# A change to a kernel

A Trainium2 kernel in raw Bass. Each change is traced through the code before it is run; then its result is given, and at the end why.

## The inputs

From the reference program:

~~~python
kernel_name = 'mk_adj_preln_d2_adj_r2_e0e623'
~~~

The reference program's inputs, by name, type and shape:

~~~text
x: float32 [3327, 256]
adj: float32 [3327, 3327]
L0_gnn_W_sa: float32 [256, 256]
L0_gnn_a_sa: float32 [1, 512]
L0_gnn_W_gcnb: float32 [256, 256]
L0_gnn_b_gcnb: float32 [256]
L0_gnn_Wa: float32 [1, 512]
L0_gnn_ba: float32 [1]
L0_gnn_Wb: float32 [1, 512]
L0_gnn_bb: float32 [1]
L1_gnn_weight: float32 [256, 256]
L1_gnn_bias: float32 [256]
L1_gnn_node_w: float32 [256, 1]
L1_gnn_edge_w: float32 [256, 256]
~~~

## The kernel

This version passes the check below. Parts that the changes do not touch are left out, as marked.

~~~python
from contextlib import ExitStack
import concourse.bass as bass
from concourse import mybir
from concourse.alu_op_type import AluOpType as ALU
ACT = mybir.ActivationFunctionType
F32, F16, BF16, U32, I32 = mybir.dt.float32, mybir.dt.float16, mybir.dt.bfloat16, mybir.dt.uint32, mybir.dt.int32
X, XY = mybir.AxisListType.X, mybir.AxisListType.XY
P = 128
BANK = 512
H_SCALE = 16.0
W_TOP = 64.0
OUT_SCALE = 1.0 / 16.0
UNSCALE = 1.0 / (H_SCALE * W_TOP * OUT_SCALE)
G_SCALE = 1024.0
MASKED = 1.0e30
# ... lines 16 to 24 left out
def build(nc, x, adj, W_sa, a_sa, W_gcnb, b_gcnb, Wa, ba, Wb, bb, weight, bias, node_w, edge_w, out):
    N, D = x.shape
    KC = D // P
    T = -(-N // P)
    NP = T * P
    TAIL = N - (T - 1) * P
    assert D == 256 and T % 2 == 0 and 0 < TAIL < P
    CHUNKS = [(c, min(BANK, NP - c)) for c in range(0, NP, BANK)]
    NCH = len(CHUNKS)
    CV = D + 2
    BPB = BANK // P
    GROUPS_T = [(g, min(2 * BPB, T - g)) for g in range(0, T, 2 * BPB)]
# ... lines 37 to 44 stand in the diff
    SB = 4
    assert PAIRS % 2 == 1 and PAIRS > 2 * SB
    with ExitStack() as ctx:
        def sb(name, shape, dt=F32):
            return ctx.enter_context(nc.sbuf_tensor(name, shape, dt))
        def sem(name):
            return ctx.enter_context(nc.semaphore(name))
        xres = sb("xres", [P, T, D])
        ident = sb("ident", [P, P])
# ... lines 54 to 65 left out
        rstd = sb("rstd", [P, T])
        tmp_t = sb("tmp_t", [P, T])
        tmp_n = sb("tmp_n", [P, T])
        shift = sb("shift", [P, T])
# ... lines 70 to 74 left out
        nodes = sb("nodes", [P, T])
# ... lines 76 to 89 left out
        hn = [slb[:, 0:RB * D].rearrange("p (b d) -> p b d", b=RB),
# ... lines 91 to 102 left out
        raw = [adjt[:, :, :].bitcast(F16).rearrange("p b n -> p (b n)"), wide[:, 0:2 * NP]]
        mask_all = [m.bitcast(BF16) for m in raw]
        masks = [m.rearrange("p (u m i) -> p m u i", u=2, i=P) for m in mask_all]
        scores = [m[:, :, :].rearrange("p b n -> p (b n)").rearrange("p (m u i) -> p m u i", u=2, i=P)
                  for m in (chain, adjr)]
        ehl16 = ehl[:, :, :].bitcast(F16)
        num = ehl16.rearrange("p b (q t i) -> p b q t i", q=2, i=P)
        rows_t = ehl16.rearrange("p q (k n) -> p q k n", k=KC)
        chain_t = chain[:, :, :].rearrange("p b (t i) -> p b t i", i=P)
        run_max = slb[:, 0:BANK]
# ... lines 113 to 115 left out
        smr = chain[0:6, 1, :]
        def col(n):
            return cvec[:, n:n + 1]
        srmin, nmx, nmx_all, gbias, zmax, zmax_all, zsum, zsum_all, zinv, l1scale, lnb, fac, lowest = map(col, range(13))
        adj_turned = nc.dram_tensor("adj_turned", [T, P, NP], F16, kind="Internal").ap()
        sl_row = nc.dram_tensor("sl_row", [1, NP], F32, kind="Internal").ap()
        tb = [ctx.enter_context(nc.psum_tensor(f"turn{k}", [P, BANK], F32)) for k in range(4)]
        acc_a = [ctx.enter_context(nc.psum_tensor(f"acc_a{b}", [P, BANK], F32)) for b in range(2)]
        acc_b = [ctx.enter_context(nc.psum_tensor(f"acc_b{b}", [P, BANK], F32)) for b in range(2)]
        sc_bank, mx_bank, bc_bank = tb, acc_a[0], acc_a[1]
        edge_bank = [[acc_a[0], acc_a[1]], [tb[2], tb[3]]]
        y_bank, v_bank = tb, acc_a + acc_b
        tb16 = [bank[:, :].bitcast(F16) for bank in tb]
        pad_zero = sem("pad_zero")
        x_loaded = [sem(f"x_loaded{n}") for n in range(len(X_PARTS))]
        cast_ok = sem("cast_ok")
        w_pow2 = sem("w_pow2")
        w_loaded, b_loaded = sem("w_loaded"), sem("b_loaded")
        adj_ready = [sem(f"adj_ready{b}") for b in range(2)]
        adj_pad = sem("adj_pad")
        ident_ok = sem("ident_ok")
        pool_sum = sem("pool_sum")
        u_ok = sem("u_ok")
# ... lines 139 to 145 stand in the diff
        rows_lo = sem("rows_lo")
        small_done = sem("small_done")
        nmx_ok = sem("nmx_ok")
        g_ok = sem("g_ok")
        cols_ok = sem("cols_ok")
        gcol_ok = sem("gcol_ok")
        small_mm, small_out = sem("small_mm"), sem("small_out")
        sl_stored = sem("sl_stored")
        slb_ok = sem("slb_ok")
# ... lines 155 to 177 left out
        supp_hi = sem("supp_hi")
        supp_lo = sem("supp_lo")
        z_ok = sem("z_ok")
# ... lines 181 to 184 left out
        adj_saved = [sem(f"adj_saved{b}") for b in range(2)]
        raw_loaded = [sem(f"raw_loaded{b}") for b in range(2)]
        mb_ok = sem("mb_ok")
        sc_mm = sem("sc_mm")
        scan_ok = sem("scan_ok")
        mx_ok = sem("mx_ok")
        mxt_mm = sem("mxt_mm")
        negm_ok = sem("negm_ok")
        bc_mm = sem("bc_mm")
# ... lines 194 to 200 stand in the diff
        o_ok = sem("o_ok")
        stored = sem("stored")
        vec_mark, pool_mark = sem("vec_mark"), sem("pool_mark")
        adj_rows = adj[:, :]
        def split_product(pe, psum, parts_l, parts_r, start=True, stop=True):
            n = len(parts_l[0])
            for i, (a, c) in enumerate((a, c) for k in range(n) for a, c in
                                       ((parts_l[0][k], parts_r[0][k]), (parts_l[0][k], parts_r[1][k]),
                                        (parts_l[1][k], parts_r[0][k]))):
# ... lines 210 to 213 left out
        def blocks(k):
            return range(k * BPB, min((k + 1) * BPB, T))
        block = ctx.enter_context(nc.Block())
        @block.sync
        def _(sp):
# ... lines 219 to 221 left out
            for n, (t, m) in enumerate(X_PARTS):
                m = min(m, T - 1 - t)
                sp.dma_start(xres[:, t:t + m, :],
                             x[t * P:(t + m) * P, :].rearrange("(t p) d -> p t d", p=P)).then_inc(x_loaded[n], 16)
            sp.wait_ge(pad_zero, 1)
            sp.dma_start(xres[0:TAIL, T - 1, :], x[body:N, :]).then_inc(x_loaded[-1], 16)
            sp.wait_ge(w_loaded, 16 * W_LOADS)
            def load(t, b, rows=P):
                sp.dma_start(adjr[0:rows, b, 0:N], adj_rows[bass.ds(t * P, rows), :]).then_inc(adj_ready[b], 16)
            def save(t, b):
                sp.wait_ge(turn_out, NG * (t + 1))
                sp.dma_start(adj_turned[bass.ds(t, 1), :, :].squeeze(),
# ... lines 234 to 238 left out
            sp.wait_ge(small_out, NCH)
            sp.dma_start(sl_row[:, :], smr[5:6, :]).then_inc(sl_stored, 16)
# ... lines 241 to 244 left out
            with sp.Fori(0, T - 7, 2) as t0:
                for b in range(2):
                    save(t0 + b, b)
                    sp.wait_ge(cast_ok, t0 + b + 3)
                    load(t0 + b + 4, b)
# ... lines 250 to 257 left out
            def load_raw(q, par):
                sp.dma_start(raw[par].rearrange("p (u n) -> p u n", u=2),
                             adj_turned[bass.ds(2 * q, 2), :, :].rearrange("u p n -> p u n")).then_inc(raw_loaded[par], 16)
# ... lines 261 to 265 left out
            sp.wait_ge(edge_mm, KC * NCH)
            load_raw(1, 1)
            with sp.Fori(2, PAIRS - 2, 2) as q0:
                for par in range(2):
                    sp.wait_ge(scan_ok, PAIRS * (q0 + par - 1))
                    load_raw(q0 + par, par)
            sp.wait_ge(scan_ok, PAIRS * (PAIRS - 2))
            load_raw(PAIRS - 1, 0)
        @block.gpsimd
        def _(pool):
# ... lines 276 to 283 left out
            nc.gpsimd.partition_all_reduce(amax_all[:, :], amax[:, :], P, bass.bass_isa.ReduceOp.max).then_inc(pool_sum, 1)
# ... lines 285 to 289 left out
            for n, (c, w) in enumerate(SPLITS):
                nc.gpsimd.tensor_scalar(whi[:, :, c:c + w], wall[:, :, c:c + w], 1.0, 0.0, ALU.mult, ALU.add).then_inc(w_hi, 1)
                pool.wait_ge(w_hi, n + 1)
                nc.gpsimd.tensor_tensor(wlo[:, :, c:c + w], wall[:, :, c:c + w], whi[:, :, c:c + w],
                                        ALU.subtract).then_inc(w_split, 1)
            def cast(t, b, first=False):
# ... lines 296 to 299 left out
                nc.gpsimd.tensor_scalar(adj16[:, :], adjr[:, b, :], 1.0, 0.0, ALU.mult, ALU.add).then_inc(cast_ok, 1)
# ... lines 301 to 303 left out
            nc.gpsimd.partition_all_reduce(nmx_all, nmx, P, bass.bass_isa.ReduceOp.max).then_inc(pool_sum, 1)
            def low(t, b, first):
                pool.wait_ge(num_hi, t + 1)
                if not first:
                    pool.wait_ge(v_done, t - 1)
                nc.gpsimd.tensor_tensor(num[:, b, 1], chain_t[:, b], num[:, b, 0], ALU.subtract).then_inc(num_lo, 1)
            cast(1, 1)
            low(0, 0, True)
            cast(2, 0)
            low(1, 1, True)
            cast(3, 1)
            with pool.Fori(2, T - 3, 2) as t0:
                for b in range(2):
                    low(t0 + b, b, False)
# ... lines 318 to 323 stand in the diff
            pool.wait_ge(zmax_in, 1)
            nc.gpsimd.partition_all_reduce(zmax_all, zmax, P, bass.bass_isa.ReduceOp.max).then_inc(pool_sum, 1)
            pool.wait_ge(zexp_ok, 1)
            nc.gpsimd.partition_all_reduce(zsum_all, zsum, P, bass.bass_isa.ReduceOp.add).then_inc(pool_sum, 1)
# ... lines 328 to 339 stand in the diff
                          allow_slow_non_contiguous=True).then_inc(w_loaded, 16)
            for q in range(2):
                for n, g in enumerate((Wa, Wb)):
                    act.dma_start(wall[:, :, SM + 2 * q + n:SM + 2 * q + n + 1],
                                  g[0:1, q * D:(q + 1) * D].rearrange("o (k p) -> p k o", p=P),
                                  allow_slow_non_contiguous=True).then_inc(w_loaded, 16)
                act.dma_start(arow[:, q, :], a_sa[0, q * D:(q + 1) * D].partition_broadcast(P)).then_inc(w_loaded, 16)
            act.dma_start(bg[:, :], b_gcnb.partition_broadcast(P)).then_inc(b_loaded, 16)
# ... lines 348 to 374 stand in the diff
                                     scale=OUT_SCALE).then_inc(y_hi_ok, 1)
            with act.Fori(0, T // RB * RB - RB + 1, RB) as t0:
                for b in range(RB):
                    y_high(t0 + b, b)
            for t in range(T // RB * RB, T):
                y_high(t, t % RB)
            act.wait_ge(g_ok, 1)
            nc.scalar.activation(gcol[:, :], sm[:, :, 4], ACT.Exp, bias=gbias, scale=-0.01).then_inc(gcol_ok, 1)
            nc.scalar.activation(eps_col[:, :], sm[:, :, 5], ACT.Exp, bias=gbias, scale=0.01).then_inc(gcol_ok, 1)
            act.wait_ge(gcol_ok, 3)
            def v_high(t, b):
                act.wait_ge(v_mm, t + 1)
                nc.scalar.activation(v_hi[:, bass.ds(t, 1), 0:D].squeeze(), v_bank[b][:, 0:D], ACT.Copy,
                                     scale=tmp_t[:, bass.ds(t, 1)]).then_inc(v_hi_ok, 1)
            def gate_tanh(t, b):
                act.wait_ge(gate_in, t + 1)
                nc.scalar.activation(tg[:, b, :], gates[:, b, :], ACT.Tanh, scale=0.5).then_inc(gate_out, 1)
            def mix_tanh(t, b):
                act.wait_ge(mix_in, t + 1)
                nc.scalar.activation(act_out[:, b, :], mix[:, b, :], ACT.Tanh, scale=0.5).then_inc(mix_out, 1)
            def expo(t, b):
                act.wait_ge(relu_ok, t + 1)
                nc.scalar.activation(chain[:, b, :], chain[:, b, :], ACT.Exp, scale=-0.99).then_inc(exp_ok, 1)
            def turned(t, b, g, early=False):
# ... lines 399 to 404 left out
                nc.scalar.activation(adj_t[:, b, m:m + n].rearrange("p t i -> p (t i)"), tb16[g][:, 0:n * P],
                                     ACT.Copy).then_inc(turn_out, 1)
            def numer_high(t, b, early=False):
# ... lines 408 to 410 left out
                nc.scalar.activation(num[:, b, 0], chain_t[:, b], ACT.Copy).then_inc(num_hi, 1)
# ... lines 412 to 415 left out
            def v_highs(start, end):
                with act.Fori(start, end - RB + 1, RB) as t0:
                    for b in range(RB):
                        v_high(t0 + b, b)
# ... lines 420 to 429 left out
            with act.Fori(2, T - 1, 2) as t0:
                for b in range(2):
                    t = t0 + b
                    gate_tanh(t - 2, b)
                    expo(t, b)
                    turned(t, b, 0)
                    turned(t, b, 1)
                    mix_tanh(t - 2, b)
                    turned(t, b, 2)
                    turned(t, b, 3)
# ... lines 440 to 470 stand in the diff
                    act.wait_ge(edge_mm, KC * k + m + 1)
                    nc.scalar.activation(eh_t[0][:, m, bass.ds(c, w)], edge_bank[par][m][:, 0:w], ACT.Copy,
                                         scale=OUT_SCALE).then_inc(edge_hi, 1)
            with act.Fori(0, NCH - 2, 2) as k0:
                for par in range(2):
                    edge_high(k0 + par, (k0 + par) * BANK, BANK, par)
            edge_high(NCH - 1, *CHUNKS[-1], 0)
            act.wait_ge(zneg_ok, 1)
            nc.scalar.activation(nodes[:, :], nodes[:, :], ACT.Exp, bias=zmax_all, accum_out=zsum).then_inc(zexp_ok, 1)
            def make_mask(q, par):
                act.wait_ge(raw_loaded[par], 8 * (q - par) + 16)
                nc.scalar.activation(mask_all[par], raw[par], ACT.Identity, bias=lowest, scale=MASKED).then_inc(mb_ok, 1)
            def numer(t, u, par, first=False):
# ... lines 484 to 486 left out
                nc.scalar.activation(num[:, u, 0], scores[par][:, :, u, :], ACT.Exp, bias=lnb,
                                     scale=l1scale).then_inc(p_hi, 1)
                act.wait_ge(p_hi, t + 1)
                nc.scalar.activation(scores[par][:, :, u, :], scores[par][:, :, u, :], ACT.Exp, bias=lnb,
                                     scale=l1scale).then_inc(expd, 1)
            def store(t):
                act.wait_ge(o_ok, t + 1)
                act.dma_start(out[bass.ds(t * P, P), :], xres[:, bass.ds(t, 1), :].squeeze()).then_inc(stored, 16)
            def pair(p, par, first=False, masks_left=True):
                numer(2 * p, 0, par, first)
                if masks_left:
                    make_mask(p + 2, par)
                if not first:
                    store(2 * p - 2)
# ... lines 501 to 508 stand in the diff
                    pair(p0 + n, 1 - n)
            pair(PAIRS - 2, 1, masks_left=False)
            pair(PAIRS - 1, 0, masks_left=False)
            store(T - 2)
            act.wait_ge(o_ok, T)
            act.dma_start(out[(T - 1) * P:N, :], xres[0:TAIL, T - 1, :]).then_inc(stored, 16)
            act.wait_ge(stored, 16 * T)
        @block.vector
        def _(vec):
# ... lines 518 to 526 left out
            v.memset(xres[96:P, T - 1, :], 0.0).then_inc(pad_zero, 1)
            step(v.memset(lnb, LN_EXP_SCALE))
            step(v.memset(lowest, -MASKED))
            step(v.memset(wall[:, :, WCOLS - 1:WCOLS], 0.0))
            def x_stats(n):
                t, m = X_PARTS[n]
                vec.wait_ge(x_loaded[n], 16 if n + 1 < len(X_PARTS) else 32)
                for b in range(m):
                    v.bn_stats(stats[:, t + b, :], xres[:, t + b, :]).then_inc(st_ok, 1)
# ... lines 536 to 538 left out
            for k in range(KC):
                for q, c in ((1, U_R), (0, U_L)):
                    v.tensor_tensor_reduce(out=scrap[:, q], in0=wall[:, k, SA:SA + D], in1=arow[:, q, :], scale=1.0,
                                           scalar=0.0, op0=ALU.mult, op1=ALU.add, accum_out=wall[:, k, c:c + 1]).then_inc(u_ok, 1)
# ... lines 543 to 548 left out
            def norm_steps(a, z):
                st = stats[:, a:z, :]
                me, te, va, rs, sh = (m[:, a:z] for m in (mean, tmp_n, var, rstd, shift))
                free(v.tensor_tensor(me, st[:, :, 1], st[:, :, 4], ALU.add))
                free(v.tensor_tensor(va, st[:, :, 2], st[:, :, 5], ALU.add))
                step(v.tensor_tensor(te, st[:, :, 1], st[:, :, 4], ALU.subtract))
                yield
                free(v.tensor_scalar(va, va, 1.0 / D, EPS_LN, ALU.mult, ALU.add))
                step(v.scalar_tensor_tensor(out=te, in0=te, scalar=0.25, in1=te, op0=ALU.mult, op1=ALU.mult))
                step(v.tensor_tensor(va, va, te, ALU.add))
                yield
                step(v.tensor_scalar(rs.bitcast(I32), va.bitcast(I32), -0.5, RSQRT_BITS, ALU.mult, ALU.add))
                for scale in (1.0, 1.0, H_SCALE):
                    step(v.scalar_tensor_tensor(out=te, in0=rs, scalar=-0.5 * scale, in1=rs, op0=ALU.mult, op1=ALU.mult))
                    yield
                    step(v.tensor_tensor(te, te, va, ALU.mult))
# ... lines 565 to 574 stand in the diff
                                       in0=tb[b][:, 0:D].rearrange("p (k n) -> p k n", k=KC), scalar=0.0,
                                       in1=rows_t[:, 0, :, bass.ds(t * P, P)], op0=ALU.max,
# ... lines 577 to 582 stand in the diff
            step(v.reciprocal(wscale[:, :], pow2[:, :]))
            step(v.tensor_scalar(wscale[:, :], wscale[:, :], W_TOP, None, ALU.mult))
            v.nop().then_inc(w_pow2, 1)
# ... lines 586 to 604 stand in the diff
            step(v.tensor_scalar(nmx, srmin, -1.0, None, ALU.mult))
            v.nop().then_inc(nmx_ok, 1)
            def y_low(t, b):
                vec.wait_ge(y_hi_ok, t + 1)
                v.scalar_tensor_tensor(out=y_lo[:, bass.ds(t, 1), 0:D].squeeze(), in0=y_bank[b][:, 0:D],
                                       scalar=OUT_SCALE, in1=y_hi[:, bass.ds(t, 1), 0:D].squeeze(),
                                       op0=ALU.mult, op1=ALU.subtract).then_inc(y_lo_ok, 1)
            with vec.Fori(0, T // RB * RB - RB + 1, RB) as t0:
                for b in range(RB):
                    y_low(t0 + b, b)
# ... lines 615 to 618 left out
            v.nop().then_inc(g_ok, 1)
# ... lines 620 to 622 left out
            step(v.tensor_tensor(y_lo[:, :, D:D + 2], sm[:, :, 0:2], y_hi[:, :, D:D + 2], ALU.subtract))
            v.nop().then_inc(cols_ok, 1)
            vec.wait_ge(gcol_ok, 2)
            step(v.tensor_scalar(tmp_t[:, :], gcol[:, :], OUT_SCALE, None, ALU.mult))
            v.nop().then_inc(gcol_ok, 1)
            def sums(t, b):
                v.tensor_tensor(chain_t[:, b], slb[:, bass.ds(t * P, P)].unsqueeze(1).broadcast_to([P, T, P]),
                                srt[:, :].unsqueeze(2).broadcast_to([P, T, P]), ALU.add).then_inc(sum_ok, 1)
# ... lines 631 to 633 left out
            def v_low(t, b):
                vec.wait_ge(v_hi_ok, t + 1)
                v.scalar_tensor_tensor(out=v_lo[:, bass.ds(t, 1), 0:D].squeeze(), in0=v_bank[b][:, 0:D],
                                       scalar=tmp_t[:, bass.ds(t, 1)], in1=v_hi[:, bass.ds(t, 1), 0:D].squeeze(),
                                       op0=ALU.mult, op1=ALU.subtract).then_inc(v_lo_ok, 1)
            def v_lows(start, end):
                with vec.Fori(start, end - RB + 1, RB) as t0:
                    for b in range(RB):
                        v_low(t0 + b, b)
# ... lines 643 to 652 left out
            def finish_a(t, b):
                vec.wait_ge(v_done, t + 1)
                v.scalar_tensor_tensor(out=gates[:, b, :], in0=acc_a[b][:, D:D + 2], scalar=unsc[:, G_SM:G_SM + 1],
                                       in1=rab[:, bass.ds(t, 1), :].squeeze(), op0=ALU.mult, op1=ALU.add).then_inc(gate_in, 1)
                v.tensor_scalar(den[:, b, 0:1], acc_b[b][:, D:D + 1], eps_col[:, bass.ds(t, 1)], None,
                                ALU.add).then_inc(fin, 1)
                v.scalar_tensor_tensor(out=mix[:, b, :], in0=acc_a[b][:, 0:D], scalar=unsc[:, G_GC:G_GC + 1],
                                       in1=bg[:, :], op0=ALU.mult, op1=ALU.add).then_inc(fin, 1)
                vec.wait_ge(fin, FIN * t + 1)
                v.reciprocal(den[:, b, 1:2], den[:, b, 0:1]).then_inc(fin, 1)
            def finish_b(t, b):
                vec.wait_ge(gate_out, t + 1)
                v.tensor_scalar(tg[:, b, :], tg[:, b, :], 0.5, 0.5, ALU.mult, ALU.add).then_inc(fin, 1)
                vec.wait_ge(fin, FIN * t + 4)
                v.tensor_scalar(den[:, b, 2:3], tg[:, b, 0:1], den[:, b, 1:2], fac, ALU.mult, ALU.mult).then_inc(fin, 1)
                v.tensor_scalar(mix[:, b, :], mix[:, b, :], tg[:, b, 1:2], None, ALU.mult).then_inc(fin, 1)
                vec.wait_ge(fin, FIN * t + 6)
                v.scalar_tensor_tensor(out=mix[:, b, :], in0=acc_b[b][:, 0:D], scalar=den[:, b, 2:3],
                                       in1=mix[:, b, :], op0=ALU.mult, op1=ALU.add).then_inc(mix_in, 1)
            def finish_c(t, b):
                vec.wait_ge(mix_out, t + 1)
                v.tensor_scalar(act_out[:, b, :], act_out[:, b, :], 0.5, 0.5, ALU.mult, ALU.add).then_inc(fin, 1)
                vec.wait_ge(fin, FIN * t + 7)
                xt = xres[:, bass.ds(t, 1), :].squeeze()
                v.tensor_tensor(xt, act_out[:, b, :], xt, ALU.add).then_inc(fin, 1)
                vec.wait_ge(fin, FIN * t + 8)
                v.bn_stats(stats[:, bass.ds(t, 1), :].squeeze(), xt).then_inc(fin, 1)
# ... lines 680 to 694 left out
            def columns():
                step(v.tensor_scalar(gcol[:, :], gcol[:, :], G_SCALE, None, ALU.mult))
                step(v.tensor_copy(v_hi[:, :, D], gcol[:, :]))
                step(v.tensor_tensor(v_lo[:, :, D], gcol[:, :], v_hi[:, :, D], ALU.subtract))
                v.nop().then_inc(cols_ok, 1)
            attend(0, 0, True)
            vec.wait_ge(b_loaded, 16 * 4)
            for n in range(2):
                step(v.tensor_scalar(rab[:, :, n], sm[:, :, 2 + n], bab[:, n:n + 1], None, ALU.add))
            step(v.tensor_scalar(eps_col[:, :], eps_col[:, :], EPS_ATT * G_SCALE, None, ALU.mult))
            step(v.tensor_scalar(fac, unsc[:, G_SA:G_SA + 1], G_SCALE, None, ALU.mult))
            attend(1, 1, True)
            with vec.Fori(2, T - 1, 2) as t0:
                for b in range(2):
# ... lines 709 to 717 stand in the diff
            finish_a(T - 1, 1)
# ... lines 719 to 729 stand in the diff
            def rows_and_support(start, end):
# ... lines 731 to 750 stand in the diff
                    vec.wait_ge(edge_hi, KC * k + m + 1)
                    v.scalar_tensor_tensor(out=eh_t[1][:, m, bass.ds(c, w)], in0=edge_bank[par][m][:, 0:w],
                                           scalar=OUT_SCALE, in1=eh_t[0][:, m, bass.ds(c, w)], op0=ALU.mult,
                                           op1=ALU.subtract).then_inc(edge_lo, 1)
            with vec.Fori(0, NCH - 2, 2) as k0:
                for par in range(2):
                    edge_low(k0 + par, (k0 + par) * BANK, BANK, par)
            edge_low(NCH - 1, *CHUNKS[-1], 0)
            vec.wait_ge(pool_sum, 3)
            step(v.tensor_reduce(zmax, nodes[:, :], X, ALU.max))
            v.nop().then_inc(zmax_in, 1)
            vec.wait_ge(pool_sum, 4)
            step(v.tensor_scalar(zmax_all, zmax_all, -1.0, None, ALU.mult))
            v.nop().then_inc(zneg_ok, 1)
            vec.wait_ge(pool_sum, 5)
            step(v.reciprocal(zinv, zsum_all))
            step(v.tensor_scalar(nodes[:, :], nodes[:, :], zinv, unsc[:, G_WT:G_WT + 1], ALU.mult, ALU.mult))
            F1 = 3
            def scan(p, par, c, first=False):
                if c == 0:
                    vec.wait_ge(mb_ok, p + 1)
                    if not first:
                        vec.wait_ge(p_lo, 2 * p - 2)
                vec.wait_ge(sc_mm, PAIRS * p + c + 1)
                v.tensor_tensor(scores[par][:, 2 * c:2 * c + 2],
                                sc_bank[c % SB][:, :].rearrange("p (m u i) -> p m u i", u=2, i=P),
                                masks[par][:, 2 * c:2 * c + 2], ALU.add).then_inc(scan_ok, 1)
# ... lines 778 to 781 left out
            def off(p, par, u):
                vec.wait_ge(bc_mm, p + 1)
                v.tensor_tensor(scores[par][:, :, u, :], scores[par][:, :, u, :],
                                bc_bank[:, u * P:(u + 1) * P].unsqueeze(1).broadcast_to([P, T, P]), ALU.add).then_inc(sub_ok, 1)
            def biggest(p, par, c, first=False):
                vec.wait_ge(scan_ok, PAIRS * p + c + 1)
                if c > 1:
                    vec.wait_ge(mx_ok, (PAIRS - 1) * p + c - 1)
                elif not first:
                    vec.wait_ge(mxt_mm, p)
                chunk = [scores[par][:, 2 * n:2 * n + 2].rearrange("p m u i -> p (m u i)") for n in (0, c)]
                v.tensor_tensor(run_max, chunk[0] if c == 1 else run_max, chunk[1], ALU.max).then_inc(mx_ok, 1)
            def keep(par, u):
                v.tensor_scalar(den[:, u, 3:4], negm[:, par, u:u + 1], 0.5 * MASKED, None, ALU.is_lt).then_inc(keep_ok, 1)
            def finish(t, b):
                vec.wait_ge(o_mm, t + 1)
                v.reciprocal(den[:, b, 0:1], acc_b[b][:, D:D + 1]).then_inc(fin1, 1)
                vec.wait_ge(fin1, F1 * t + 1)
                vec.wait_ge(keep_ok, t + 1)
                v.tensor_scalar(den[:, b, 1:2], den[:, b, 0:1], nodes[:, bass.ds(t, 1)], den[:, b, 3:4],
                                ALU.mult, ALU.mult).then_inc(fin1, 1)
                vec.wait_ge(fin1, F1 * t + 2)
                xt = xres[:, bass.ds(t, 1), :].squeeze()
                v.scalar_tensor_tensor(out=mix[:, b, :], in0=acc_b[b][:, 0:D], scalar=den[:, b, 1:2], in1=xt,
                                       op0=ALU.mult, op1=ALU.add).then_inc(fin1, 1)
                vec.wait_ge(fin1, F1 * t + 3)
                v.tensor_tensor(xt, mix[:, b, :], bw[:, :], ALU.add).then_inc(o_ok, 1)
            def pair(p, par, first=False, last=False):
                for c in range(PAIRS):
                    if not last:
# ... lines 812 to 828 left out
                if not last:
                    biggest(p + 1, 1 - par, PAIRS - 1)
            for c in range(PAIRS):
                scan(0, 0, c, True)
                if c > 0:
                    biggest(0, 0, c, True)
            pair(0, 0, first=True)
            with vec.Fori(1, PAIRS - 3, 2) as p0:
                for n in range(2):
# ... lines 838 to 843 stand in the diff
        def _(pe):
            pe.wait_ge(ident_ok, 3)
            def lhs(t):
                return [[rows_t[:, q, k, bass.ds(t * P, P)] for k in range(KC)] for q in range(2)]
            def wcols(c, w):
                return [[m[:, k, c:c + w] for k in range(KC)] for m in (whi, wlo)]
            def row_turn(layer, t, b, first=False):
                pe.wait_ge(hn_done, T * layer + t + 1)
                if not first:
                    pe.wait_ge(rows_lo, T * layer + t - RB + 1)
                for k in range(KC):
                    tr = nc.tensor.transpose(tb[b][:, k * P:(k + 1) * P], hn[layer][:, b, k * P:(k + 1) * P], ident[:, :])
                tr.then_inc(hn_turned, 1)
            def small_rows(k, c, w, first=False):
                pe.wait_ge(rows_lo, k * BPB + min(BPB, w // P))
                if not first:
                    pe.wait_ge(small_out, k)
                split_product(pe, acc_a[0][0:6, 0:w], wcols(SM, 6),
                              [[rows_t[:, q, j, bass.ds(c, w)] for j in range(KC)] for q in range(2)]).then_inc(small_mm, 1)
            for t in range(BPB):
                row_turn(0, t, t % RB, t < RB)
            for n in range(BPB):
                row_turn(0, BPB + n, n % RB)
            pe.wait_ge(w_split, 1)
            small_rows(0, *CHUNKS[0], True)
            with pe.Fori(2, NCH - 1) as k:
                for n in range(BPB):
                    row_turn(0, k * BPB + n, n % RB)
                small_rows(k - 1, (k - 1) * BANK, BANK)
            for t in range((NCH - 1) * BPB, T):
                row_turn(0, t, t % RB)
            small_rows(NCH - 2, *CHUNKS[-2])
            small_rows(NCH - 1, *CHUNKS[-1])
# ... lines 877 to 880 left out
            def project_rest(banks, c, done, read):
                with pe.Fori(RB, T // RB * RB - RB + 1, RB) as t0:
                    for b in range(RB):
                        project(t0 + b, banks[b], c, done, read)
# ... lines 885 to 889 left out
            pe.wait_ge(small_out, NCH)
            for t in range(T):
                tr = nc.tensor.transpose(acc_b[0][:, t * 8:t * 8 + 6], smr[:, t * P:(t + 1) * P], ident[0:6, 0:6])
# ... lines 893 to 904 left out
            def gather(t, b, g):
                pe.wait_ge(turn_out, NG * t + g + 1)
                m0, n = GROUPS_T[g]
                for m in range(m0, m0 + n):
                    for q, y in enumerate((y_hi, y_lo)):
                        mm = nc.tensor.matmul(acc_a[b][:, 0:CV], adj_t[:, b, m], y[:, m, :],
# ... lines 911 to 913 left out
            def attend(t, b, last=False):
                pe.wait_ge(num_hi, t + 1)
                for m in range(T):
                    for q, y in enumerate((v_hi, v_lo)):
                        nc.tensor.matmul(acc_b[b][:, 0:D + 1], num[:, b, 0, m], y[:, m, 0:D + 1],
                                         start=(m == 0 and q == 0), stop=False)
                if last:
# ... lines 921 to 923 left out
                for m in range(T):
                    mm = nc.tensor.matmul(acc_b[b][:, 0:D + 1], num[:, b, 1, m], v_hi[:, m, 0:D + 1],
                                          start=False, stop=(m == T - 1))
                mm.then_inc(v_done, 1)
            def tile0(t, b, last=False):
                pe.wait_ge(mix_in, t - 1)
                for g in range(NG):
                    if not last:
                        turn(t + 1, g)
                    gather(t, b, g)
                attend(t, b, last)
# ... lines 935 to 950 left out
            for g in range(NG):
                turn(2, g)
            attend(1, 1)
            with pe.Fori(2, T - 3, 2) as t0:
                for b in range(2):
                    tile0(t0 + b, b)
            tile0(T - 2, 0)
            tile0(T - 1, 1, last=True)
            def support(t, b, first=False):
                pe.wait_ge(rows_lo, T + t + 1)
                if not first:
                    pe.wait_ge(supp_lo, t - 1)
                split_product(pe, acc_b[b][:, 0:D + 1], lhs(t), wcols(WT, D + 1)).then_inc(supp_mm, 1)
            for t in range(RB, 2 * RB):
                row_turn(1, t, t % RB)
            pe.wait_ge(w_split, len(SPLITS))
            pe.wait_ge(mix_in, T)
            for t in range(RB):
                support(t, t % 2, t < 2)
            with pe.Fori(2 * RB, T // RB * RB - RB + 1, RB) as t0:
                for b in range(RB):
                    row_turn(1, t0 + b, b)
                    support(t0 + b - RB, b % 2)
# ... lines 974 to 977 left out
            def edge(k, c, w, par, first=False):
                for m in range(KC):
                    if not first:
                        pe.wait_ge(edge_lo, KC * (k - 2) + m + 1)
                    split_product(pe, edge_bank[par][m][:, 0:w], wcols(ED + m * P, P),
                                  [[rows_t[:, q, j, bass.ds(c, w)] for j in range(KC)] for q in range(2)]).then_inc(edge_mm, 1)
            edge(0, 0, BANK, 0, first=True)
            edge(1, BANK, BANK, 1, first=True)
            with pe.Fori(2, NCH - 2, 2) as k0:
                for par in range(2):
                    edge(k0 + par, (k0 + par) * BANK, BANK, par)
            edge(NCH - 1, *CHUNKS[-1], 0)
            pe.wait_ge(edge_lo, KC * NCH)
            pe.wait_ge(supp_lo, T)
            pe.wait_ge(ones_ok, 2)
            def score(p, c, first=False):
                if c >= SB or not first:
                    pe.wait_ge(scan_ok, PAIRS * p + c - SB + 1 if c >= SB else PAIRS * p - PAIRS + max(range(c, PAIRS, SB)) + 1)
                for n in range(2):
                    m = 2 * c + n
                    mm = split_product(pe, sc_bank[c % SB][:, n * 2 * P:(n + 1) * 2 * P],
                                       [[eh_t[q][:, j, m * P:(m + 1) * P] for j in range(KC)] for q in range(2)],
                                       [[eh_t[q][:, j, bass.ds(p * 2 * P, 2 * P)] for j in range(KC)] for q in range(2)])
                mm.then_inc(sc_mm, 1)
            def turn_max(p, first=False):
                pe.wait_ge(mx_ok, (PAIRS - 1) * (p + 1))
# ... lines 1004 to 1008 left out
                                                 run_max[:, (2 * n + u) * P:(2 * n + u + 1) * P], ident[:, :])
                tr.then_inc(mxt_mm, 1)
            def spread_max(p, par, first=False):
                pe.wait_ge(negm_ok, p + 1)
                if not first:
                    pe.wait_ge(sub_ok, 2 * p)
                for u in range(2):
                    tr = nc.tensor.transpose(bc_bank[:, u * P:(u + 1) * P],
# ... lines 1017 to 1023 stand in the diff
                        pe.wait_ge(p_hi, t + 1)
# ... lines 1025 to 1031 stand in the diff
                if end == 3 * T:
                    mm.then_inc(o_mm, 1)
            def pair(p, par, first=False, second=False, last=False):
                for c in range(PAIRS):
                    if not last:
                        score(p + 1, c)
                    a, z = 12 * c, 12 * (c + 1)
                    if a < 3 * T and not first:
                        rows_out(p - 1, 1, a, min(z, 3 * T), second)
                    if c == 0:
# ... lines 1042 to 1048 stand in the diff
                score(0, c, True)
            pair(0, 0, first=True)
            pair(1, 1, second=True)
            with pe.Fori(2, PAIRS - 2, 2) as p0:
# ... lines 1053 to 1059 stand in the diff
    import numpy as _np
    import concourse.bacc as _bacc
    from concourse import mybir as _mybir
    from concourse.bass_utils import run_bass_kernel_spmd as _run
    nc = _bacc.Bacc("TRN2", target_bir_lowering=False, num_devices=1)
    arrays, args = {}, []
    for name in _INS:
        a = _np.ascontiguousarray(inputs[name])
        arrays[f"in_{name}"] = a
# ... lines 1069 to 1073 left out
~~~

## The check

Each version is built for the chip and then run in the instruction-level simulator with its race detector on. The run must end, and the outputs must be finite and agree with the reference within bounds. A version can fail by a data race, a semaphore race, a deadlock, NaN or inf, wrong values, a read of memory that it has not written, or a refusal by the build. The simulator fills memory that was never written with NaN and refuses most reads of bytes that still belong to an earlier tile.

## Change 1, to the kernel above

~~~diff
--- before.py
+++ after.py
@@ -37,8 +37,9 @@
     NG = len(GROUPS_T)
     X_PARTS = [(0, 6), (6, 6), (12, 6), (18, T - 18)]
     W_LOADS = 11
+    RB = 4
+    LOOPED = (T - RB) // RB * RB
     SUP = 4
-    RB = 4
     assert NG == 4
     assert NCH == 7
     PAIRS = T // 2
@@ -139,7 +140,7 @@
         w_amax = sem("w_amax")
         w_scaled, w_hi, w_split = sem("w_scaled"), sem("w_hi"), sem("w_split")
         dve = sem("dve")
-        norm_ok = sem("norm_ok")
+        fac_ok = sem("fac_ok")
         hn_done = sem("hn_done")
         hn_turned = sem("hn_turned")
         rows_hi = sem("rows_hi")
@@ -194,7 +195,7 @@
         sub_ok = sem("sub_ok")
         expd = sem("expd")
         p_hi = sem("p_hi")
-        p_lo = sem("p_lo")
+        p_lo, p_lo_last = sem("p_lo"), sem("p_lo_last")
         o_mm = sem("o_mm")
         fin1 = sem("fin1")
         keep_ok = sem("keep_ok")
@@ -318,6 +319,10 @@
                     cast(t0 + b + 2, b)
             low(T - 2, 0, False)
             low(T - 1, 1, False)
+            def make_mask(par):
+                pool.wait_ge(raw_loaded[par], 16)
+                nc.gpsimd.tensor_scalar(mask_all[par], raw[par], MASKED, -MASKED, ALU.mult, ALU.add).then_inc(mb_ok, 1)
+            make_mask(0)
             pool.wait_ge(z_ok, T)
             nc.gpsimd.affine_select(out=nodes[:, T - 1:T], in_=nodes[:, T - 1:T], compare_op=ALU.is_gt,
                                     fill=-MASKED, base=TAIL, pattern=[[0, 1]], channel_multiplier=-1).then_inc(pool_sum, 1)
@@ -328,12 +333,16 @@
             def low(t, u, par):
                 pool.wait_ge(expd, t + 1)
                 nc.gpsimd.tensor_tensor(num[:, u, 1], scores[par][:, :, u, :], num[:, u, 0], ALU.subtract).then_inc(p_lo, 1)
+            make_mask(1)
             for u in range(2):
                 low(u, u, 0)
-            with pool.Fori(1, PAIRS - 1, 2) as p0:
+            with pool.Fori(1, PAIRS - 3, 2) as p0:
                 for n in range(2):
                     for u in range(2):
                         low(2 * (p0 + n) + u, u, 1 - n)
+            low(T - 4, 0, 1)
+            low(T - 3, 1, 1)
+            low(T - 2, 0, 0)
         @block.scalar
         def _(act):
             act.dma_start(wall[:, :, ND:ND + 1], node_w.rearrange("(k p) c -> p k c", p=P),
@@ -348,27 +357,26 @@
             act.dma_start(bw[:, :], bias.partition_broadcast(P)).then_inc(b_loaded, 16)
             act.dma_start(bab[:, 0:1], ba.partition_broadcast(P)).then_inc(b_loaded, 16)
             act.dma_start(bab[:, 1:2], bb.partition_broadcast(P)).then_inc(b_loaded, 16)
-            def norm(layer, t, b, first=False):
-                if not first:
-                    act.wait_ge(hn_turned, T * layer + t - RB + 1)
-                nc.scalar.activation(hn[layer][:, b, :], xres[:, bass.ds(t, 1), :].squeeze(), ACT.Identity,
-                                     bias=shift[:, bass.ds(t, 1)], scale=rstd[:, bass.ds(t, 1)]).then_inc(hn_done, 1)
             def high(layer, t, b):
                 act.wait_ge(hn_turned, T * layer + t + 1)
                 nc.scalar.activation(rows_t[:, 0, :, bass.ds(t * P, P)],
                                      tb[b][:, 0:D].rearrange("p (k n) -> p k n", k=KC), ACT.Relu).then_inc(rows_hi, 1)
-            act.wait_ge(norm_ok, 1)
-            for t in range(RB):
-                norm(0, t, t, True)
-            LOOPED = (T - RB) // RB * RB
-            with act.Fori(0, LOOPED - RB + 1, RB) as t0:
-                for b in range(RB):
-                    high(0, t0 + b, b)
-                    norm(0, t0 + b + RB, b)
-            for t in range(LOOPED, T):
+            def small_row(k, c, w):
+                act.wait_ge(small_mm, k + 1)
+                nc.scalar.activation(smr[:, bass.ds(c, w)], acc_a[0][0:6, 0:w], ACT.Copy, scale=fac[0:6]).then_inc(small_out, 1)
+            for t in range(BPB):
                 high(0, t, t % RB)
-                if t + RB < T:
-                    norm(0, t + RB, t % RB)
+            for t in range(BPB, 2 * BPB):
+                high(0, t, t % RB)
+            act.wait_ge(fac_ok, 1)
+            with act.Fori(2, NCH - 1) as k:
+                for n in range(BPB):
+                    high(0, k * BPB + n, n % RB)
+                small_row(k - 2, (k - 2) * BANK, BANK)
+            for t in range((NCH - 1) * BPB, T):
+                high(0, t, t % RB)
+            for k in range(NCH - 3, NCH):
+                small_row(k, *CHUNKS[k])
             def y_high(t, b):
                 act.wait_ge(y_mm, t + 1)
                 nc.scalar.activation(y_hi[:, bass.ds(t, 1), 0:D].squeeze(), y_bank[b][:, 0:D], ACT.Copy,
@@ -440,31 +448,24 @@
                     numer_high(t, b)
             gate_tanh(T - 2, 0)
             mix_tanh(T - 2, 0)
-            act.wait_ge(norm_ok, 2)
-            for t in range(RB):
-                norm(1, t, t, True)
             act.wait_ge(v_done, T - 1)
             for t in range(RB):
                 high(1, t, t)
-            for t in range(RB, 2 * RB):
-                norm(1, t, t % RB)
             gate_tanh(T - 1, 1)
             mix_tanh(T - 1, 1)
             def support_high(t, b):
                 act.wait_ge(supp_mm, t + 1)
+                nc.scalar.activation(nodes[:, bass.ds(t, 1)], acc_b[b][:, D:D + 1], ACT.Copy, scale=fac).then_inc(z_ok, 1)
                 nc.scalar.activation(s_hi[:, bass.ds(t, 1), 0:D].squeeze(), acc_b[b][:, 0:D], ACT.Copy,
                                      scale=OUT_SCALE).then_inc(supp_hi, 1)
-            with act.Fori(RB, LOOPED - RB + 1, RB) as t0:
+            act.wait_ge(fac_ok, 2)
+            with act.Fori(RB, T // RB * RB - RB + 1, RB) as t0:
                 for b in range(RB):
                     high(1, t0 + b, b)
-                    norm(1, t0 + b + RB, b)
                     support_high(t0 + b - SUP, (b - SUP) % 2)
-            act.wait_ge(norm_ok, 3)
-            for t in range(LOOPED, T + SUP):
+            for t in range(T // RB * RB, T + SUP):
                 if t < T:
                     high(1, t, t % RB)
-                if t + RB < T:
-                    norm(1, t + RB, t % RB)
                 support_high(t - SUP, (t - SUP) % 2)
             def edge_high(k, c, w, par):
                 for m in range(KC):
@@ -501,8 +502,6 @@
                 numer(2 * p + 1, 1, par, first)
                 if not first:
                     store(2 * p - 1)
-            make_mask(0, 0)
-            make_mask(1, 1)
             pair(0, 0, first=True)
             with act.Fori(1, PAIRS - 3, 2) as p0:
                 for n in range(2):
@@ -565,10 +564,14 @@
                     step(v.scalar_tensor_tensor(out=rs, in0=te, scalar=1.5 * scale, in1=rs, op0=ALU.add, op1=ALU.mult))
                     yield
                 step(v.scalar_tensor_tensor(out=sh, in0=me, scalar=-0.5, in1=rs, op0=ALU.mult, op1=ALU.mult))
-                v.nop().then_inc(norm_ok, 1)
             def norm_stats(a, z):
                 for _ in norm_steps(a, z):
                     pass
+            def norm(layer, t, b, first=False):
+                if not first:
+                    vec.wait_ge(hn_turned, T * layer + t - RB + 1)
+                v.tensor_scalar(hn[layer][:, b, :], xres[:, bass.ds(t, 1), :].squeeze(), rstd[:, bass.ds(t, 1)],
+                                shift[:, bass.ds(t, 1)], ALU.mult, ALU.add).then_inc(hn_done, 1)
             def rows_low(layer, t, b):
                 vec.wait_ge(rows_hi, T * layer + t + 1)
                 v.scalar_tensor_tensor(out=rows_t[:, 1, :, bass.ds(t * P, P)],
@@ -577,6 +580,8 @@
                                        op1=ALU.subtract).then_inc(rows_lo, 1)
             vec.wait_ge(st_ok, T)
             norm_stats(0, T)
+            for t in range(RB):
+                norm(0, t, t, True)
             vec.wait_ge(pool_sum, 1)
             step(v.tensor_scalar(amax_all[:, :], amax_all[:, :], 1e-30, None, ALU.max))
             step(v.tensor_scalar(pow2[:, :].bitcast(U32), amax_all[:, :].bitcast(U32), 0x7F800000, None, ALU.bitwise_and))
@@ -586,19 +591,15 @@
             step(v.tensor_scalar(unsc[:, :], pow2[:, :], UNSCALE, None, ALU.mult))
             step(v.tensor_tensor(l1scale, unsc[:, G_ED:G_ED + 1], unsc[:, G_ED:G_ED + 1], ALU.mult))
             step(v.tensor_scalar(fac, unsc[:, G_SM:G_SM + 1], OUT_SCALE, None, ALU.mult))
-            def small_row(k, c, w):
-                vec.wait_ge(small_mm, k + 1)
-                v.tensor_scalar(smr[:, bass.ds(c, w)], acc_a[0][0:6, 0:w], fac[0:6], None, ALU.mult).then_inc(small_out, 1)
-            for t in range(BPB):
+            v.nop().then_inc(fac_ok, 1)
+            with vec.Fori(0, LOOPED - RB + 1, RB) as t0:
+                for b in range(RB):
+                    rows_low(0, t0 + b, b)
+                    norm(0, t0 + b + RB, b)
+            for t in range(LOOPED, T):
                 rows_low(0, t, t % RB)
-            with vec.Fori(1, NCH - 1) as k:
-                for n in range(BPB):
-                    rows_low(0, k * BPB + n, n % RB)
-                small_row(k - 1, (k - 1) * BANK, BANK)
-            for t in range((NCH - 1) * BPB, T):
-                rows_low(0, t, t % RB)
-            small_row(NCH - 2, *CHUNKS[-2])
-            small_row(NCH - 1, *CHUNKS[-1])
+                if t + RB < T:
+                    norm(0, t + RB, t % RB)
             vec.wait_ge(small_done, 1)
             step(v.tensor_copy(sm[:, :, :], acc_b[0][:, 0:8 * T].rearrange("p (t c) -> p t c", c=8)[:, :, 0:6]))
             step(v.tensor_reduce(srmin, sm[:, :, 4], X, ALU.min))
@@ -709,9 +710,13 @@
                     attend(t0 + b, b)
             vec.wait_ge(fin, FIN * (T - 2))
             norm_stats(0, T - 2)
+            for t in range(RB):
+                norm(1, t, t, True)
             finish_a(T - 2, 0)
             finish_b(T - 2, 0)
             finish_c(T - 2, 0)
+            for t in range(RB, 2 * RB):
+                norm(1, t, t % RB)
             vec.wait_ge(v_done, T)
             for t in range(RB):
                 rows_low(1, t, t)
@@ -719,11 +724,11 @@
             finish_b(T - 1, 1)
             finish_c(T - 1, 1)
             step(v.tensor_scalar(fac, unsc[:, G_ND:G_ND + 1], OUT_SCALE, None, ALU.mult))
+            v.nop().then_inc(fac_ok, 1)
             v.memset(s_hi[:, :, D:CV], 1.0).then_inc(ones_ok, 1)
             v.memset(s_lo[:, :, D:CV], 0.0).then_inc(ones_ok, 1)
             def support_low(t, b):
                 vec.wait_ge(supp_hi, t + 1)
-                v.tensor_scalar(nodes[:, bass.ds(t, 1)], acc_b[b][:, D:D + 1], fac, None, ALU.mult).then_inc(z_ok, 1)
                 v.scalar_tensor_tensor(out=s_lo[:, bass.ds(t, 1), 0:D].squeeze(), in0=acc_b[b][:, 0:D],
                                        scalar=OUT_SCALE, in1=s_hi[:, bass.ds(t, 1), 0:D].squeeze(),
                                        op0=ALU.mult, op1=ALU.subtract).then_inc(supp_lo, 1)
@@ -731,20 +736,24 @@
                 with vec.Fori(start, end - RB + 1, RB) as t0:
                     for b in range(RB):
                         rows_low(1, t0 + b, b)
+                        norm(1, t0 + b + RB, b)
                         support_low(t0 + b - SUP, (b - SUP) % 2)
             rows_and_support(RB, 2 * RB)
             vec.wait_ge(fin, FIN * T)
             steps = norm_steps(T - 2, T)
             for t in range(2 * RB, 4 * RB):
                 rows_low(1, t, t % RB)
+                norm(1, t + RB, t % RB)
                 next(steps, None)
                 support_low(t - SUP, (t - SUP) % 2)
             for _ in steps:
                 pass
-            rows_and_support(4 * RB, T // RB * RB)
-            for t in range(T // RB * RB, T + SUP):
+            rows_and_support(4 * RB, LOOPED)
+            for t in range(LOOPED, T + SUP):
                 if t < T:
                     rows_low(1, t, t % RB)
+                if t + RB < T:
+                    norm(1, t + RB, t % RB)
                 support_low(t - SUP, (t - SUP) % 2)
             def edge_low(k, c, w, par):
                 for m in range(KC):
@@ -838,6 +847,8 @@
                     pair(p0 + n, 1 - n)
             pair(PAIRS - 2, 1)
             pair(PAIRS - 1, 0, last=True)
+            vec.wait_ge(expd, T)
+            v.tensor_tensor(num[:, 1, 1], scores[0][:, :, 1, :], num[:, 1, 0], ALU.subtract).then_inc(p_lo_last, 1)
             finish(T - 2, 0)
             finish(T - 1, 1)
         @block.tensor
@@ -1017,7 +1028,7 @@
                                              negm[:, par, u:u + 1].broadcast_to([P, P]), ident[:, :])
                 tr.then_inc(bc_mm, 1)
             ROW_STEPS = [(0, s, m) for m in range(T) for s in (s_hi, s_lo)] + [(1, s_hi, m) for m in range(T)]
-            def rows_out(pair_no, u, start, end, first=False):
+            def rows_out(pair_no, u, start, end, first=False, final=False):
                 t = 2 * pair_no + u
                 for n in range(start, end):
                     if n == 0:
@@ -1025,7 +1036,10 @@
                         if not first:
                             pe.wait_ge(fin1, F1 * (t - 1))
                     if n == 2 * T:
-                        pe.wait_ge(p_lo, t + 1)
+                        if final:
+                            pe.wait_ge(p_lo_last, 1)
+                        else:
+                            pe.wait_ge(p_lo, t + 1)
                     a, s, m = ROW_STEPS[n]
                     mm = nc.tensor.matmul(acc_b[u][:, 0:D + 1], num[:, u, a, m], s[:, m, 0:D + 1],
                                           start=(n == 0), stop=(n == 3 * T - 1))
@@ -1042,7 +1056,7 @@
                         turn_max(p, first)
                     if c == 1:
                         spread_max(p, par, first)
-                    if z > 3 * T:
+                    if z > 3 * T and not last:
                         rows_out(p, 0, max(a - 3 * T, 0), z - 3 * T, first)
             F1 = 3
             for c in range(PAIRS):
@@ -1053,7 +1067,10 @@
                 for n in range(2):
                     pair(p0 + n, n)
             pair(PAIRS - 1, 0, last=True)
-            rows_out(PAIRS - 1, 1, 0, 3 * T)
+            rows_out(PAIRS - 1, 0, 0, 2 * T)
+            rows_out(PAIRS - 1, 1, 0, 2 * T)
+            rows_out(PAIRS - 1, 0, 2 * T, 3 * T)
+            rows_out(PAIRS - 1, 1, 2 * T, 3 * T, final=True)
 _INS = ['x', 'adj', 'L0_gnn_W_sa', 'L0_gnn_a_sa', 'L0_gnn_W_gcnb', 'L0_gnn_b_gcnb', 'L0_gnn_Wa', 'L0_gnn_ba',
         'L0_gnn_Wb', 'L0_gnn_bb', 'L1_gnn_weight', 'L1_gnn_bias', 'L1_gnn_node_w', 'L1_gnn_edge_w']
 def kernel(**inputs):
~~~

### Trace

1. Hunks in order.
- `RB`/`LOOPED` move to the head.
- `norm_ok` is replaced by `fac_ok`, and `p_lo_last` is added.
- Pool gets `make_mask(0)` before `z_ok` and `make_mask(1)` before `low(0..1)`. Its last `low` calls are unrolled, without t = T-1.
- ACT loses `norm` and the first two masks. It gains `small_row` (`acc_a[0]` to `smr`) and the `nodes` copy (`acc_b`), both with `fac`.
- Vector gains `norm` in both layers, loses `small_row` and the `nodes` op, and gains the last low part.
- PE `rows_out` gets `final`, and the last pair's two rows are split at 2T.

2. Sizes. `NCH == 7` gives T from 25 to 28. T is even and `PAIRS % 2 == 1`, so T = 26, PAIRS = 13, NP = 3328, LOOPED = 20, and the last chunk is 256 wide.

3. Does layer 0 normalise every tile once, without overwriting `hn`? Vector does 0..3, then `Fori(0, 17, 4)` gives rows_low 0..19 and norm 4..23. The tail 20..25 adds norm 24 and 25. norm(t) waits `hn_turned` t-3, so PE has read slot t-4. The first read of `rstd` and `shift` follows `step(...)` on the same queue. The body of `step` is left out, but it is the form that many dependent pairs use. Both pointer scalars are fp32. PE waits `hn_done`, now incremented by one engine only. Coverage and slot reuse are right.

4. Do PE and ACT deadlock around `small_row`? PE turns 0..7 and issues small_rows(0). At k=2 it turns 8..11, and small_rows(1) then needs `small_out` 1. ACT does high 0..7, waits `fac_ok` 1, does high 8..11, then small_row(0). ACT's high 8..11 needs only turns that PE has already issued, so 1 arrives. At k=5 PE needs 4, and ACT gives small_row(3) after high 20..23. After high 24 and 25 ACT runs small_row(4), which serves small_rows(5) (needs 5); small_row(5) then serves small_rows(6) (needs 6). Vector increments `fac_ok` before its loop, and in printed lines needs nothing from ACT for it but the loads at the head of ACT's queue. No cycle.

5. Are the `small_row` operands legal and ordered? ACT reads PSUM partitions 0..5 with `scale=fac[0:6]`, a [6,1] pointer, and writes fp32 `smr`. Copy with a pointer scale already appears in `v_high`. `acc_a[0]` is rewritten only after `small_out`, so the bank is not shared in time. `fac` is next rewritten for `G_SA`, long after `small_done`, which PE reaches only after `small_out, NCH`. The `smr` bytes in `chain` are first reused by `sums`, after `small_done` and the `slb` load that follows `sl_stored`. Bytes and bank are safe.

6. Layer 1 start. Vector does norm(1, 0..3) after `norm_stats(0, T - 2)`, before finish_a(T-2). norm 4..7 waits `hn_turned` T+1..T+4, from row turns inside PE's hidden `if last:` lines in tile T-1. PE's tile T-1 needs `mix_in` T-2, which vector has passed. It needs `num_hi` T, which ACT gives before high(1, ...). So the waits resolve if the hidden turns stand there, as the printed `range(RB, 2 * RB)` suggests.

7. Does the earlier write of `hn[1]` meet another user of its bytes? Old ACT norms came after mix_tanh(T-2). Now vector has passed at least `v_done` T-2 and its own sums for T-1. The line that places `hn[1]` is left out. If it overlay `adj_t`, which PE's last gathers may still read, a race would follow; if it overlies `slb` or a free buffer, nothing would. This cannot be decided from the printed lines.

8. Second `fac`. ACT issues high(1,0..3), gate_tanh(T-1), mix_tanh(T-1), then waits `fac_ok` 2. Vector's finish_b and finish_c of T-1 need exactly those tanh outputs, then it writes `fac` and increments. Finish_b's read of the old `fac` completed before `mix_in` through `FIN * t + 6`. No cycle and no stale scale.

9. Layer 1 loop. Vector: rows_low 4..7 with norm 8..11, then 8..15 with norm 12..19, `rows_and_support(16, 20)` with norm 20..23, tail norm 24 and 25. `for _ in steps` has finished by then, so tiles 24 and 25 have statistics. norm(t+4) waits what rows_low(t) already implied. PE support(2) needs `supp_lo` 1: vector's rows_low(4), norm(8), support_low(0); norm(8) needs row turn 4, issued earlier. support(3) works likewise through norm(9).

10. `nodes` on ACT. It reads `acc_b[b]` after `supp_mm`. The s_hi copy follows and carries `supp_hi`, vector waits for that, and PE reuses the bank after `supp_lo`. The Trainium skill's PSUM page calls the ScalarE queue strict FIFO, and both reads are on it. Pool's select waits `z_ok` T, and vector reads `nodes` after `pool_sum` 3.

11. Masks on Pool. `MASKED, -MASKED` gives 0 for 1 and -1e30 for 0, as before; both operands are SBUF. `make_mask(0)` waits `raw_loaded[0]` 16. The guards of load_raw(0) are left out, and the printed edge work does not need Pool afterwards. load_raw(1) waits only `edge_mm`, and Pool's wait comes after the softmax sums, which do not depend on it. Later loads wait `scan_ok` 13 and 26, after masks 0 and 1 were consumed, so the raw waits are unambiguous.

12. `mb_ok` now has two incrementing engines. Can ACT's make_mask(2) satisfy scan(1)'s wait for 2? It follows numer(0), which needs the offset row. `spread_max` sits at c == 1, and vector's pair starts each c with the next pair's scan, so `scan(1, 1, 0)` has passed its wait of 2 before off(0). Ordered, given numer's hidden wait on `sub_ok`.

13. Pool lows: `Fori(1, 10, 2)` covers pairs 1..10, then 22, 23, 24. `p_lo` ends at 25. scan needs at most 22, and rows_out for t=24 needs 25. Row 25 comes from vector after `expd` 26, with the same operands Pool used, and PE waits `p_lo_last` 1.

14. Tail cycle? Vector's pair 12 must do finish 22 and 23 first (only T-2 and T-1 remain printed), so ACT's store(22) passes and numer(25) runs. PE rows_out(12,1) needs `p_hi` 26 and `fin1` 72 = 3*24, given by finish(23). The two open groups are in `acc_b[0]` and `acc_b[1]`, separate banks. Each is counted once in `o_mm` at end 3T, in order 25, 26.

15. Weighing. No printed line gives a fault. The riskiest access is vector's early norm(1, 0..3) into the hidden `hn[1]`; next is the shared `mb_ok`, closed by `vec.wait_ge(mb_ok, p + 1)` before the offset. For `hn` reuse, `vec.wait_ge(hn_turned, T * layer + t - RB + 1)` closes the slots. The forecast is a pass, with a data race on `hn[1]` as the main alternative.

Verdict before the run: it passes the check (chance of passing: 75 in 100).

### Result

The version passed the check.

## Why change 1 passed

A near version failed with a data race:

~~~text
PsumBankConflict: PSUM bank conflict (core 0): DVE READ(acc_b0) and the earlier Activation READ(acc_b0) both use PSUM bank 6, partitions 0-31, and nothing orders them: the earlier instruction is Activation instruction #313 and engine DVE is only synchronized with Activation instructions through #312.
Prior Instruction I-730 : ACT Activation out=[dt.float32@nodes_set:R[Activation_tmp_728][[26, 128], [1, 1]]] in=[dt.float32@acc_b0_set+256:[[512, 128], [1, 1]], 0, dt.float32@cvec_set+11:[[13, 128], [1, 1]], 0] func=ActivationFunctionType.Copy  update:S[z_ok]++1
[cut]
~~~

From that version to this one:

~~~diff
--- before.py
+++ after.py
@@ -456,7 +456,7 @@
             def support_high(t, b):
                 act.wait_ge(supp_mm, t + 1)
+                nc.scalar.activation(nodes[:, bass.ds(t, 1)], acc_b[b][:, D:D + 1], ACT.Copy, scale=fac).then_inc(z_ok, 1)
                 nc.scalar.activation(s_hi[:, bass.ds(t, 1), 0:D].squeeze(), acc_b[b][:, 0:D], ACT.Copy,
                                      scale=OUT_SCALE).then_inc(supp_hi, 1)
-                nc.scalar.activation(nodes[:, bass.ds(t, 1)], acc_b[b][:, D:D + 1], ACT.Copy, scale=fac).then_inc(z_ok, 1)
             act.wait_ge(fac_ok, 2)
             with act.Fori(RB, T // RB * RB - RB + 1, RB) as t0:
@@ -972,5 +972,4 @@
                 if not first:
                     pe.wait_ge(supp_lo, t - 1)
-                    pe.wait_ge(z_ok, t - 1)
                 split_product(pe, acc_b[b][:, 0:D + 1], lhs(t), wcols(WT, D + 1)).then_inc(supp_mm, 1)
             for t in range(RB, 2 * RB):
@@ -1002,5 +1001,4 @@
             pe.wait_ge(edge_lo, KC * NCH)
             pe.wait_ge(supp_lo, T)
-            pe.wait_ge(z_ok, T)
             pe.wait_ge(ones_ok, 2)
             def score(p, c, first=False):
~~~

The easiest place to break is `support_high`, where ACT now reads column `D` of `acc_b[b]` into `nodes` beside its `s_hi` read, while vector's `support_low` reads the same bank. Only `supp_hi` orders vector behind ACT.

In this version the `nodes` copy is issued first and the `s_hi` copy, which carries `.then_inc(supp_hi, 1)`, second. The Trainium skill's PSUM page calls the ScalarE queue strict FIFO, so `vec.wait_ge(supp_hi, t + 1)` covers both ACT reads. PE then reuses the bank after `supp_lo`, which follows vector's read.

The near version issued the `nodes` copy after the increment. Its message names that copy, I-730, reading `acc_b0` at +256 (column `D`) and updating `z_ok`, as Activation #313, with DVE synchronized only through #312. PE's waits on `z_ok` kept PE away but not vector. Two reads suffice: the PSUM page says two engines on one bank and quadrant collide, reads against reads included. Swapping the lines makes `supp_hi` cover the copy, so PE's `z_ok` waits can go.

On a chip. No chip run of this version is shown, and a pass in the simulator leaves that open.

The trace in hindsight. Step 10 decided it: it names the copy order, `supp_hi`, the FIFO queue and `supp_lo`. T = 26 agrees with the `[26, 128]` stride in the message, and the recounts hold: `p_lo` ends at 25, PE's last `fin1` wait is 72, and the layer 0 and layer 1 norms cover every tile.

Steps 6, 7, 12 and 14 rested partly on left-out lines: PE's `if last:` part, the place of `hn[1]`, numer's wait on `sub_ok`, and vector's pair body. The pass settles these for the simulator only. Step 15 ranked `hn[1]` and `mb_ok` as the risks and omitted the `acc_b` read that the near run shows to be delicate.

To carry over. When a second PSUM read moves to an engine whose semaphore already releases another engine's read of that bank, check that the increment sits on the last of the reads, not on an earlier one; two reads alone can conflict.
